# Audio downsampling, recurrent time mixing and top-two expert feed-forward

A Trainium2 kernel in raw Bass, and a series of changes to it. Each change is traced through the code, then its result is given.

`tokens_to_experts` handles 32 sequences as 16 pairs in a software pipeline of five steps, driven by `rounds`: a filter by matmuls, a layer norm, a decaying weighted average over time, a projection with residual, and the choice of two of eight experts per token. For the average, ScalarE copies keys into `kpad` and values into `v`, VectorE scans a running maximum into `pp` and the weighted sums into `sa` and `sb_`, and Pool fills column 0 of `kpad` and `e2sv` with the state before the first token. `experts` then gathers each expert's tokens and weights and runs the two feed-forward matmuls. Every engine has its own instruction stream, and counted semaphores such as `pads`, `seeded`, `kr_taken`, `diffs` and `state` order them. `Pair.at` turns a pair's number into the count to wait for.

## The inputs

The reference program's inputs, by name, type and shape:

~~~text
x: float32 [32, 750, 256]
L0_tok_h0: float32 [8]
L0_attn_Wk: float32 [256, 256]
L0_attn_Wr: float32 [256, 256]
L0_attn_Wo: float32 [256, 256]
L0_attn_time_decay: float32 [256]
L0_attn_time_first: float32 [256]
L0_ffn_router_w: float32 [256, 8]
L0_ffn_router_b: float32 [8]
L0_ffn_W1: float32 [8, 256, 1024]
L0_ffn_b1: float32 [8, 1024]
L0_ffn_W2: float32 [8, 1024, 256]
L0_ffn_b2: float32 [8, 256]
~~~

## The kernel

This version passes the check below. Parts that the changes do not touch are left out, as marked.

~~~python
from contextlib import ExitStack
import concourse.bass as bass
from concourse import mybir
ALU = mybir.AluOpType
ACT = mybir.ActivationFunctionType
F32 = mybir.dt.float32
F32R = mybir.dt.float32r
BF16 = mybir.dt.bfloat16
I32 = mybir.dt.int32
U32 = mybir.dt.uint32
AX = mybir.AxisListType
P = 128
B, T_IN, C = 32, 750, 256
TAPS = 8
T_MID = (T_IN + TAPS - 1) // 2
T = (T_MID + TAPS - 1) // 2
LEFT = TAPS - 2
NTOK = B * T
PAIRS = B // 2
HC = C // P
SEQ = 2 * HC
TP = T + 1
REST = T - P
K_FIRST = (4 * (P - 1) + 4) // P
K_REST = -(-(T_IN - (4 * P - 3 * LEFT)) // P)
STARTS = [P * n for n in range(K_FIRST)] + [T_IN - P * (K_REST - n) for n in range(K_REST)]
NKI = len(STARTS)
assert K_FIRST * P > 4 * (P - 1) + 3 and STARTS[K_FIRST] <= 4 * P - 3 * LEFT
KM, NKM = 126, 3
PAIR_TOK = 2 * T
E, FF = 8, 1024
FC = FF // P
TS = 384
R = TS // P
NT = (2 * NTOK + E * (TS - 1)) // TS
MAXT = NTOK // TS
REG = NTOK + TS
NC = NT + 1
ROW = C + 3
LIST = E * REG + TS
NOGRP = E * REG // R
WROW = 2 * FF + FC * C + FC
W2AT, B1AT = 2 * FF, 2 * FF + FC * C
NEG = -1e38
EPS = 1e-5
EMAX = 2.0 ** 54
CAP = 2.0 ** 55
SEED = 2.0 ** -26
BAND1, BAND2 = 2 * P + 2 * KM + LEFT, 4 * KM + 2 * T
TAP0 = P + 2 * (KM - 1)
TAPR = LEFT + KM - 1 + 2 * KM
ROW1, ROW2 = BAND1 + 2 * (KM - 1), BAND2 + KM - 1
class Pair:
    def __init__(self, g, s):
        self.g, self.s = g, s
    def at(self, per_pair, more=0):
        return self.g * (2 * per_pair) + (per_pair * self.s + more)
    def first(self):
        return isinstance(self.g, int) and self.g == 0 and self.s == 0
    def last(self):
        return isinstance(self.g, int) and 2 * self.g + self.s == PAIRS - 1
    def slot_at(self, per_use, more=0):
        return self.g * per_use + more
STEPS = 5
class Tables:
    def __init__(self, nc, ctx):
        def sb(name, shape, dt=F32):
            return ctx.enter_context(nc.sbuf_tensor(name, shape, dt))
        self.jcol_i, self.jcol = sb("jcol_i", [P, NC], I32), sb("jcol", [P, NC])
        self.lim_i = sb("lim_i", [P, MAXT], I32)
        self.part_i, self.part = sb("part_i", [P, R + 1], I32), sb("part", [P, R + 1])
        self.ej = sb("ej", [P, NC])
        self.table = sb("table", [P, NC, 3], U32)
        self.ident = sb("ident", [P, P])
def rounds(eng, body, until=PAIRS):
    def pairs(i):
        return [Pair((i - lag) // 2, (i - lag) % 2) if 0 <= i - lag < PAIRS else None for lag in range(STEPS)]
    ahead = STEPS // 2 + 1
    for i in range(2 * ahead):
        body(*pairs(i))
    with eng.Fori(1, until // 2 - ahead + 1) as n:
        for s in range(2):
            body(*(Pair(n + (ahead - 1 - (lag + 1 - s) // 2), (s - lag) % 2) for lag in range(STEPS)))
    for i in range(until, PAIRS + STEPS - 1):
        body(*pairs(i))
def tokens_to_experts(nc, x, taps, taps_down, wkT, wrT, woT, decay, first, rw, rb, out, rows, lists, tables):
    ctx = ExitStack()
    def sb(name, shape, dt=F32):
        return ctx.enter_context(nc.sbuf_tensor(name, shape, dt))
    def ps(name, n=1):
        return ctx.enter_context(nc.psum_tensor(name, [P, 512 * n], F32))
    def sem(name):
        return ctx.enter_context(nc.semaphore(name))
    with ctx:
        wk, wr, wo = sb("wk", [P, HC, C]), sb("wr", [P, HC, C]), sb("wo", [P, HC, C])
        rws, rbs = sb("rws", [P, HC, E]), sb("rbs", [P, E])
        dec, u = sb("dec", [P, HC]), sb("u", [P, HC])
        w, nw = sb("w", [P, HC]), sb("nw", [P, HC])
        wseq = sb("wseq", [P, SEQ, TP])
        diag = sb("diag", [P, P], I32)
        band1, band2 = sb("band1", [P, BAND1]), sb("band2", [P, BAND2])
        ident = tables.ident
        before, ones = sb("before", [P, P], BF16), sb("ones", [P, P], BF16)
        filt = sb("filt", [P, K_FIRST, P])
        filt_rest = sb("filt_rest", [P, K_REST, 2, P])
        eid_i, eid = sb("eid_i", [P, E], I32), sb("eid", [P, E])
        reg_i = sb("reg_i", [P, E], I32)
        ends = sb("region_ends", [P, E])
        tok_i, tok = sb("tok_i", [P, 4], I32), sb("tok", [P, 3])
        c_eps, c_pow, c_neg = sb("c_eps", [P, 3]), sb("c_pow", [P, 3]), sb("c_neg", [P, 3])
        c_seed, c_zero = sb("c_seed", [P, SEQ, 1]), sb("c_zero", [P, SEQ, 1])
        zrow, nobody = sb("zrow", [P, R * C]), sb("nobody", [P, LIST // P], U32)
        xin = sb("xin", [P, 2, 2, NKI, C])
        h = sb("h", [P, 3 * PAIRS, C])
        st1, st2 = sb("st1", [P, 3, 6]), sb("st2", [P, 3, 6])
        mv1, mv2 = sb("mv1", [P, 3, 2]), sb("mv2", [P, 3, 2])
        ve1, rs1, mr1, nb1 = (sb(n, [P, 3]) for n in ("ve1", "rs1", "mr1", "nb1"))
        ve2, rs2, mr2, nb2 = (sb(n, [P, 3]) for n in ("ve2", "rs2", "mr2", "nb2"))
        xn = sb("xn", [P, 3, C])
        xnT = sb("xnT", [P, HC, PAIR_TOK])
        kpad = sb("kpad", [P, 2, SEQ, TP])
        v, er = sb("v", [P, 2, SEQ, T]), sb("er", [P, SEQ * T])
        pp = sb("pp", [P, SEQ, TP])
        dl = sb("dl", [P, SEQ, T])
        dist = sb("dist", [P, 2, SEQ, T])
        es, e2sv = sb("es", [P, 2, SEQ, TP]), sb("e2sv", [P, SEQ, TP])
        e1s, e2s = es[:, 0], es[:, 1]
        ey = sb("ey", [P, SEQ, T])
        sa, sb_ = sb("sa", [P, SEQ, TP]), sb("sbb", [P, SEQ, TP])
        t2, num = sb("t2", [P, SEQ, T]), sb("num", [P, SEQ * T])
        div = sb("div", [P, 2, SEQ * T])
        lnd, inv = sb("lnd", [P, 2, SEQ * T]), sb("inv", [P, 2, SEQ * T])
        oT = sb("oT", [P, HC, 3 * P])
        h1 = sb("h1", [P, 2, 3, C])
        xs = sb("xs", [P, 2, 3, ROW])
        x2T = sb("x2T", [P, HC, 3 * P])
        lg, eq, cand, oh1, lg2, cand2, oh2, place, pl1 = (
            sb(n, [P, 3, E]) for n in ("lg", "eq", "cand", "oh1", "lg2", "cand2", "oh2", "place", "pl1"))
        sel = sb("sel", [P, 3, E], BF16)
        m1, m2, i1, i2, dm, ed, ed1 = (sb(n, [P, 3]) for n in ("m1", "m2", "i1", "i2", "dm", "ed", "ed1"))
        slots, tid = sb("slots", [P, 2, 6], U32), sb("tid", [P, 2, 3], U32)
        jcol_i, jcol, lim_i, part_i, part = tables.jcol_i, tables.jcol, tables.lim_i, tables.part_i, tables.part
        ej, table, e_no = tables.ej, tables.table, eid
        cnt, nts, ends_t, start_t, onesE = (sb(n, [P, E]) for n in ("cnt", "nts", "ends_t", "start_t", "onesE"))
        grp_e = sb("grp_e", [P, E])
        more = sb("more", [P, E, MAXT])
        past, oh, pick = (sb(n, [P, NC, E]) for n in ("past", "oh", "pick"))
        ecl, grp, live, idx_f = (sb(n, [P, NC]) for n in ("ecl", "grp", "live", "idx_f"))
        conv_ps, wo_ps, kr_ps = ps("conv_ps", 2), ps("wo_ps", 2), [ps("kr_ps0"), ps("kr_ps1")]
        tp_ps, cnt_ps = ps("tp_ps"), ps("cnt_ps")
        x2_ps = tp_ps[:, 0:3 * P], wo_ps[:, 512:512 + 3 * P]
        lg_ps = cnt_ps[:, 0:24].rearrange("p (t e) -> p t e", e=E)
# ... lines 153 to 156 left out
        iotas, consts, bands, filt_done, ready = sem("iotas"), sem("consts"), sem("bands"), sem("filt_done"), sem("ready")
        setup_act, pads = sem("setup_act"), sem("pads")
        seeded = sem("seeded")
        x_loaded = [sem("x_loaded0"), sem("x_loaded1")]
        h1_stored = [sem("h1_stored0"), sem("h1_stored1")]
# ... lines 162 to 174 left out
        def tile_of_h(q, t):
            return h[:, bass.ds(q.at(3, t), 1), :].rearrange("p a c -> p (a c)")
        block = ctx.enter_context(nc.Block())
        @block.sync
        def _(sp):
# ... lines 180 to 183 left out
            def end_of_waits():
                sp.sem_inc(sp_seen, 1)
# ... lines 186 to 197 left out
            load(Pair(0, 1))
            sp.wait_ge(pads, 2)
            sp.dma_start(lists.rearrange("(p n) a -> p (n a)", p=P), nobody[:, :]).then_inc(zeroed, 16)
            sp.dma_start(rows[NTOK:NTOK + 1, :], zrow[0:1, 0:ROW]).then_inc(zeroed, 16)
            sp.dma_start(out[NTOK:NTOK + TS, :].rearrange("(p r) c -> p (r c)", p=P),
                         zrow[:, :]).then_inc(zeroed, 16)
            def put(q, dst, src, done):
                seq = dst[bass.ds(q.at(PAIR_TOK), PAIR_TOK), :].rearrange("(b t) c -> b t c", b=2)
                sp.dma_start(seq[:, 0:P, :].rearrange("b t c -> t b c"), src[:, q.s, 0:2, :]).then_inc(done[q.s], 16)
                for b in range(2):
                    sp.dma_start(seq[b, P:T, :], src[b * REST:(b + 1) * REST, q.s, 2, :]).then_inc(done[q.s], 16)
            def body(p0, p1, p2, p3, p4):
                if p3:
                    sp.wait_ge(ln2, p3.at(N_LN2, 1))
                    end_of_waits()
                    put(p3, out, h1, h1_stored)
                if p4:
                    sp.wait_ge(route, p4.at(N_ROUTE, 21))
                    end_of_waits()
                    put(p4, rows, xs, rows_stored)
                if p0 and not (isinstance(p0.g, int) and p0.g == PAIRS // 2 - 1):
                    load(Pair(p0.g + 1, p0.s))
            rounds(sp, body, PAIRS - 2)
            sp.wait_ge(zeroed, 48)
            for s in range(2):
                sp.wait_ge(h1_stored[s], 48 * (PAIRS // 2))
                sp.wait_ge(rows_stored[s], 48 * (PAIRS // 2))
                sp.wait_ge(listed[s], 96 * (PAIRS // 2))
        @block.gpsimd
        def _(pool):
            pool.iota(diag[:, :], [[1, P]], base=0, channel_multiplier=-1).then_inc(iotas, 1)
            pool.iota(eid_i[:, :], [[1, E]], base=0, channel_multiplier=0).then_inc(iotas, 1)
            pool.iota(reg_i[:, :], [[REG, E]], base=0, channel_multiplier=0).then_inc(iotas, 1)
            pool.iota(tok_i[:, 0:2], [[T, 2]], base=0, channel_multiplier=1).then_inc(iotas, 1)
            pool.iota(tok_i[:, 2:4], [[P - REST, 2]], base=P, channel_multiplier=1).then_inc(iotas, 1)
            pool.iota(jcol_i[:, :], [[1, NC]], base=0, channel_multiplier=0).then_inc(iotas, 1)
            pool.iota(lim_i[:, :], [[TS, MAXT]], base=0, channel_multiplier=0).then_inc(iotas, 1)
            pool.iota(part_i[:, 0:R], [[1, R]], base=0, channel_multiplier=R).then_inc(iotas, 1)
            pool.iota(part_i[:, R:R + 1], [[0, 1]], base=0, channel_multiplier=1).then_inc(iotas, 1)
            pool.memset(zrow[:, :], 0.0).then_inc(pads, 1)
            pool.memset(nobody[:, :], NTOK).then_inc(pads, 1)
            pool.memset(c_eps[:, :], EPS).then_inc(pads, 1)
            pool.memset(c_pow[:, :], -0.5).then_inc(pads, 1)
            pool.memset(c_neg[:, :], -1.0).then_inc(pads, 1)
            pool.memset(es[:, 0, :, 0:1], 0.0).then_inc(pads, 1)
            pool.memset(es[:, 1, :, 0:1], SEED).then_inc(pads, 1)
            pool.memset(c_seed[:, :, :], SEED).then_inc(pads, 1)
            pool.memset(c_zero[:, :, :], 0.0).then_inc(pads, 1)
            pool.wait_ge(pads, 9)
            def rstd(q, stats, n, mv, ve, rs, mr, nb, done):
                pool.wait_ge(stats, q.at(n, n))
                pool.wait_ge(done, q.at(N_RSTD))
                pool.tensor_tensor(ve[:, :], mv[:, :, 1], c_eps[:, :], ALU.add).then_inc(done, 1)
                pool.wait_ge(done, q.at(N_RSTD, 1))
                pool.tensor_tensor(rs[:, :], ve[:, :], c_pow[:, :], ALU.pow).then_inc(done, 1)
                pool.wait_ge(done, q.at(N_RSTD, 2))
                pool.tensor_tensor(mr[:, :], mv[:, :, 0], rs[:, :], ALU.mult).then_inc(done, 1)
                pool.wait_ge(done, q.at(N_RSTD, 3))
                pool.tensor_tensor(nb[:, :], mr[:, :], c_neg[:, :], ALU.mult).then_inc(done, 1)
            def body(p0, p1, p2, p3, p4):
                if p2:
                    pool.wait_ge(kr_taken, p2.at(4, 2))
                    pool.tensor_tensor(kpad[:, p2.s, :, 0:1], kpad[:, p2.s, :, 1:2], c_zero[:, :, :], ALU.add).then_inc(seeded, 1)
                    pool.wait_ge(kr_taken, p2.at(4, 4))
                    pool.wait_ge(state, p2.at(N_STATE))
                    pool.tensor_tensor(e2sv[:, :, 0:1], v[:, p2.s, :, 0:1], c_seed[:, :, :], ALU.mult).then_inc(seeded, 1)
                if p3:
                    rstd(p3, ln2, N_LN2, mv2, ve2, rs2, mr2, nb2, rstd2)
                if p0:
                    pool.wait_ge(xn_ready, p0.at(3))
                    rstd(p0, ln1, N_LN1, mv1, ve1, rs1, mr1, nb1, rstd1)
                if p4:
                    pool.wait_ge(route, p4.at(N_ROUTE, 24))
                    pool.sem_inc(slots_seen, 1)
                    for c in range(6):
                        pool.indirect_dma_start(lists, bass.IndirectOffsetOnAxis(slots[:, p4.s, c:c + 1], 0),
                                                tid[:, p4.s, c % 3:c % 3 + 1], None).then_inc(listed[p4.s], 16)
            pool.wait_ge(zeroed, 48)
            rounds(pool, body)
        @block.scalar
        def _(act):
            act.preload_act_table_set("natural_log_exp_and_others")
            act.wait_ge(params, 32)
            act.activation(nw[:, :], dec[:, :], ACT.Exp).then_inc(setup_act, 1)
            act.wait_ge(consts, 11)
            def body(p0, p1, p2, p3, p4):
                if p2:
                    act.wait_ge(state, p2.at(N_STATE))
                    act.wait_ge(diffs, p2.at(N_DIFF, 2))
                    for n, (sign, bias) in enumerate(((1.0, nw), (-1.0, w))):
                        for k in range(HC):
                            a = slice(2 * k, 2 * k + 2)
                            act.activation(dist[:, n, a, :], dl[:, a, :], ACT.Relu, bias=bias[:, k:k + 1], scale=sign).then_inc(clamped, 1)
                    act.wait_ge(clamped, p2.at(4, 4))
                    act.activation(es[:, :, :, 1:TP], dist[:, :, :, :], ACT.Exp, scale=-1.0).then_inc(exps, 1)
                if p1:
                    act.wait_ge(kr_done, p1.at(4))
                    for k in range(HC):
                        act.wait_ge(t1_done, p1.at(HC, k + 1))
                        act.activation(xnT[:, k, :], kr_ps[k][:, 0:PAIR_TOK], ACT.Copy).then_inc(t1_taken, 1)
                if p2:
                    for k in range(HC):
                        a = slice(2 * k, 2 * k + 2)
                        act.activation(ey[:, a, :], dl[:, a, :], ACT.Exp, bias=u[:, k:k + 1]).then_inc(exps, 1)
                    act.wait_ge(kr_taken, p2.at(4, 4))
                    act.activation(er[:, :], v[:, p2.s].rearrange("p a t -> p (a t)"), ACT.Exp, scale=-1.0).then_inc(er_ready, 1)
                if p0:
# ... lines 305 to 311 left out
                def kr(j):
                    k = j % 2
                    dst = (kpad[:, p1.s, 2 * k:2 * k + 2, 1:TP], v[:, p1.s, 2 * k:2 * k + 2, :])[j // 2]
                    act.wait_ge(kr_done, p1.at(4, j + 1))
                    act.activation(dst, kr_ps[k][:, 0:PAIR_TOK].rearrange("p (b t) -> p b t", b=2), ACT.Copy).then_inc(kr_taken, 1)
# ... lines 317 to 397 left out
            def body(p0, p1, p2, p3, p4):
                if p0:
                    conv_first(p0)
                if p1:
                    pe.wait_ge(xn_ready, p1.at(3, 3))
                    pe.wait_ge(kr_taken, p1.at(4))
                    for k in range(HC):
                        transposes(xn, kr_ps[k], t1_done, k, True)
                if p3:
                    project(p3)
                if p0:
                    conv_rest(p0)
                if p1:
                    if p1.first():
                        pe.wait_ge(loaded, 16 * 5)
                    pe.wait_ge(t1_taken, p1.at(HC, HC))
                    kr(p1, 0)
                if p4:
                    ranks(p4)
                if p1:
                    kr(p1, 1)
                    kr(p1, 2)
                if p3:
                    pe.wait_ge(xn2_ready, p3.at(3, 3))
                    pe.wait_ge(ln2, p3.at(N_LN2, 1))
                    pe.wait_ge(t2T_taken, p3.at(HC))
                    for k in range(HC):
                        transposes(xs[:, p3.s], x2_ps[k], t2T_done, k, False)
                if p1:
                    kr(p1, 3)
                if p3:
                    pe.wait_ge(t2T_taken, p3.at(HC, HC))
                    pe.wait_ge(route, p3.at(N_ROUTE))
                    for t in range(3):
                        for k in range(HC):
                            last = pe.matmul(cnt_ps[:, t * E:(t + 1) * E], x2T[:, k, t * P:(t + 1) * P], rws[:, k, :],
                                             start=k == 0, stop=k == HC - 1)
                    last.then_inc(lg_done, 1)
            def ranks(q):
                pe.wait_ge(route, q.at(N_ROUTE, 13))
                flat = sel[:, :, :].rearrange("p t e -> p (t e)")
                pe.matmul(rank_ps[:, 2 * E:3 * E], ones[:, :], flat[:, 0:E], start=True, stop=False, skip_group_check=True)
                pe.matmul(rank_ps[:, E:3 * E], ones[:, :], flat[:, 0:2 * E], start=False, stop=False, skip_group_check=True)
                pe.matmul(rank_ps, before[:, :], flat, start=False, stop=True, skip_group_check=True)
                for t in range(3):
                    last = pe.matmul(tot_ps, ones[:, :], sel[:, t, :], start=t == 0, stop=t == 2)
                last.then_inc(rank_done, 1)
            rounds(pe, body)
        @block.vector
        def _(dve):
            dve.wait_ge(iotas, 5)
            dve.tensor_scalar(ident[:, :], diag[:, :], 0.0, None, ALU.is_equal).then_inc(consts, 1)
            dve.tensor_scalar(before[:, :], diag[:, :], 0.0, None, ALU.is_gt).then_inc(consts, 1)
            dve.memset(ones[:, :], 1.0).then_inc(consts, 1)
            dve.memset(wseq[:, :, :], 0.0).then_inc(consts, 1)
            dve.memset(filt_rest[:, :, :, :], 0.0).then_inc(consts, 1)
            dve.tensor_copy(eid[:, :], eid_i[:, :]).then_inc(consts, 1)
            dve.tensor_copy(ends[:, :], reg_i[:, :]).then_inc(consts, 1)
            dve.tensor_copy(tok[:, 0:2], tok_i[:, 0:2]).then_inc(consts, 1)
            dve.tensor_copy(tok[0:REST, 2:3], tok_i[0:REST, 2:3]).then_inc(consts, 1)
            dve.wait_ge(consts, 9)
            dve.tensor_scalar(tok[REST:P, 2:3], tok_i[REST:P, 2:3], float(T - REST), None, ALU.add).then_inc(consts, 1)
            dve.wait_ge(params, 32)
            dve.wait_ge(setup_act, 1)
            dve.tensor_scalar(w[:, :], nw[:, :], -1.0, None, ALU.mult).then_inc(consts, 1)
            dve.wait_ge(filt_done, 1)
            dve.tensor_copy(filt[:, :, :], conv_ps[:, 0:K_FIRST * P].rearrange("p (s t) -> p s t", t=P)).then_inc(ready, 1)
            rest = conv_ps[:, 512:512 + K_REST * REST].rearrange("p (s t) -> p s t", t=REST)
            for b in range(2):
                dve.tensor_copy(filt_rest[:, :, b, b * REST:(b + 1) * REST], rest).then_inc(ready, 1)
            dve.wait_ge(consts, 11)
            for k in range(HC):
                dve.tensor_scalar(wseq[:, 2 * k:2 * k + 2, :], wseq[:, 2 * k:2 * k + 2, :], w[:, k:k + 1], None, ALU.add).then_inc(consts, 1)
            dve.wait_ge(consts, 13)
            dve.memset(wseq[:, :, 0:1], -3e38).then_inc(consts, 1)
            dve.wait_ge(consts, 14)
            dve.wait_ge(pads, 9)
            dve.wait_ge(loaded, 16 * 5)
            def aggregate(q, st, mv, n, at, done):
                dve.wait_ge(done, q.at(n, at))
                dve.sem_inc(stats_seen, 1)
                for t in range(3):
                    dve.bn_aggr(mv[:, t, :], st[:, t, :]).then_inc(done, 1)
            def flat(a):
                return a[:, :, :].rearrange("p a t -> p (a t)")
            def body(p0, p1, p2, p3, p4):
                def route_to(k):
                    if p4:
                        while routed[0] < k:
                            router[routed[0]](p4)
                            routed[0] += 1
                routed = [0]
                if p2:
                    dve.wait_ge(kr_taken, p2.at(4, 2))
                    dve.wait_ge(seeded, p2.at(2, 1))
                    dve.wait_ge(diffs, p2.at(N_DIFF))
                    dve.tensor_tensor_scan(flat(pp), flat(wseq), kpad[:, p2.s].rearrange("p a t -> p (a t)"), NEG,
                                           ALU.add, ALU.max).then_inc(diffs, 1)
                route_to(1)
                if p2:
                    dve.wait_ge(clamped, p2.at(4))
                    dve.wait_ge(exps, p2.at(N_EXP))
                    dve.wait_ge(diffs, p2.at(N_DIFF, 1))
                    dve.tensor_tensor(dl[:, :, :], kpad[:, p2.s, :, 1:TP], pp[:, :, 0:T], ALU.subtract).then_inc(diffs, 1)
                route_to(2)
                if p3:
                    dve.wait_ge(inv_ready, p3.at(2, 2))
                    dve.wait_ge(wo_done, p3.at(1))
                    dve.tensor_tensor(num[:, :], num[:, :], inv[:, 0, :], ALU.mult).then_inc(o_ready, 1)
                    route_to(4)
                    dve.wait_ge(o_ready, p3.at(N_OUT, 1))
                    for n, (a, o) in enumerate(((slice(0, P), oT[:, :, 0:2 * P]), (slice(P, T), oT[:, :, 2 * P:3 * P]))):
                        dve.tensor_tensor(o.rearrange("p k (b t) -> p k b t", b=2), *(
                            i.rearrange("p (k b t) -> p k b t", k=HC, b=2)[:, :, :, a] for i in (num[:, :], inv[:, 1, :])),
                            ALU.mult).then_inc(o_ready, 1)
                        route_to(5 + n)
                route_to(7)
                if p0:
                    dve.wait_ge(h_taken, p0.at(1, 1))
                    dve.wait_ge(ln1, p0.at(N_LN1))
                    dve.sem_inc(stats_seen, 1)
                    for t in range(3):
                        dve.bn_stats(st1[:, t, :], tile_of_h(p0, t)).then_inc(ln1, 1)
                        route_to(8 + t)
                    dve.wait_ge(rstd1, p0.at(N_RSTD))
                    aggregate(p0, st1, mv1, N_LN1, 3, ln1)
                route_to(11)
                if p2:
                    dve.wait_ge(exps, p2.at(N_EXP, 1))
                    dve.wait_ge(kr_taken, p2.at(4, 4))
                    dve.wait_ge(state, p2.at(N_STATE))
                    dve.tensor_tensor(e2sv[:, :, 1:TP], e2s[:, :, 1:TP], v[:, p2.s], ALU.mult).then_inc(state, 1)
                    route_to(12)
                    dve.tensor_tensor_scan(flat(sb_), e1s.rearrange("p a t -> p (a t)"), e2s.rearrange("p a t -> p (a t)"), 0.0,
                                           ALU.mult, ALU.add).then_inc(state, 1)
                    route_to(13)
                    dve.wait_ge(state, p2.at(N_STATE, 1))
                    dve.wait_ge(seeded, p2.at(2, 2))
                    dve.tensor_tensor_scan(flat(sa), e1s.rearrange("p a t -> p (a t)"), flat(e2sv), 0.0, ALU.mult, ALU.add).then_inc(state, 1)
                route_to(14)
                if p3:
                    dve.wait_ge(wo_done, p3.at(1, 1))
                    dve.wait_ge(h1_stored[p3.s], p3.slot_at(48))
                    dve.wait_ge(xn2_ready, p3.at(3))
                    dve.tensor_tensor(h1[:, p3.s], wo_ps[:, 0:3 * C].rearrange("p (t c) -> p t c", c=C),
                                      h[:, bass.ds(p3.at(3), 3), :], ALU.add).then_inc(ln2, 1)
                    route_to(15)
                    dve.wait_ge(ln2, p3.at(N_LN2, 1))
                    dve.wait_ge(rstd2, p3.at(N_RSTD))
                    for t in range(3):
                        dve.bn_stats(st2[:, t, :], h1[:, p3.s, t, :]).then_inc(ln2, 1)
                        route_to(16 + t)
                    aggregate(p3, st2, mv2, N_LN2, 4, ln2)
                route_to(18)
                if p2:
                    dve.wait_ge(exps, p2.at(N_EXP, 3))
                    dve.scalar_tensor_tensor(out=t2[:, :, :], in0=ey[:, :, :], scalar=CAP, in1=v[:, p2.s],
                                             op0=ALU.min, op1=ALU.mult).then_inc(state, 1)
                    route_to(20)
                    dve.wait_ge(inv_ready, p2.at(2))
                    dve.wait_ge(state, p2.at(N_STATE, 2))
                    dve.scalar_tensor_tensor(out=div[:, 0, :].rearrange("p (a t) -> p a t", t=T), in0=ey[:, :, :], scalar=CAP,
                                             in1=sb_[:, :, 0:T], op0=ALU.min, op1=ALU.add).then_inc(state, 1)
                    route_to(22)
                    dve.wait_ge(state, p2.at(N_STATE, 4))
                    dve.wait_ge(o_ready, p2.at(N_OUT))
                    dve.tensor_tensor(num[:, :].rearrange("p (a t) -> p a t", t=T), t2[:, :, :], sa[:, :, 0:T], ALU.add).then_inc(state, 1)
                    route_to(23)
                    dve.wait_ge(er_ready, p2.at(1, 1))
                    dve.tensor_scalar(div[:, 1, :], er[:, :], EMAX, 1.0, ALU.min, ALU.add).then_inc(state, 1)
                route_to(N_ROUTE)
            def over_e(a):
                return a.unsqueeze(2).to_broadcast([P, 3, E])
            def over_t(a):
                return a.unsqueeze(1).to_broadcast([P, 3, E])
            def route_step(ins):
                ins.then_inc(route, 1)
            def after(q, k):
                dve.wait_ge(route, q.at(N_ROUTE, k))
# ... lines 577 to 580 left out
            def best(q):
                after(q, 1)
                route_step(dve.tensor_reduce(m1[:, :], lg[:, :, :], AX.X, ALU.max))
# ... lines 584 to 586 left out
            def best_numbers(q):
                after(q, 3)
                route_step(dve.scalar_tensor_tensor(out=cand[:, :, :], in0=eq[:, :, :], scalar=-float(E), in1=over_t(eid[:, :]),
                                                    op0=ALU.mult, op1=ALU.add))
            def first_number(q):
                after(q, 4)
# ... lines 593 to 596 left out
            def other_logits(q):
                after(q, 6)
                route_step(dve.scalar_tensor_tensor(out=lg2[:, :, :], in0=oh1[:, :, :], scalar=-3e38, in1=lg[:, :, :],
                                                    op0=ALU.mult, op1=ALU.add))
            def second(q):
                after(q, 7)
# ... lines 603 to 606 left out
            def second_numbers(q):
                after(q, 9)
                route_step(dve.scalar_tensor_tensor(out=cand2[:, :, :], in0=eq[:, :, :], scalar=-float(E), in1=over_t(eid[:, :]),
                                                    op0=ALU.mult, op1=ALU.add))
            def second_number(q):
                after(q, 10)
# ... lines 613 to 619 left out
            def difference(q):
                route_step(dve.tensor_tensor(dm[:, :], m2[:, :], m1[:, :], ALU.subtract))
# ... lines 622 to 637 left out
            def first_places(q):
                after(q, 18)
                route_step(dve.tensor_tensor(pl1[:, :, :], place[:, :, :], oh1[:, :, :], ALU.mult))
            def second_gate(q):
                after(q, 19)
                route_step(dve.tensor_tensor(xs[:, q.s, :, C + 1], ed[:, :], xs[:, q.s, :, C], ALU.mult))
            def second_places(q):
                route_step(dve.tensor_tensor(lg2[:, :, :], place[:, :, :], oh2[:, :, :], ALU.mult))
            def first_place(q):
                after(q, 20)
# ... lines 648 to 663 left out
            def over_tiles(a):
                return a.unsqueeze(1).to_broadcast([P, NC, E])
            def over_experts(a, n=NC):
                return a.unsqueeze(2).to_broadcast([P, n, E])
# ... lines 668 to 676 left out
            step(dve.tensor_copy(part[:, :], part_i[:, :]))
            step(dve.scalar_tensor_tensor(out=cnt[:, :], in0=e_no[:, :], scalar=-float(REG), in1=ends[:, :], op0=ALU.mult, op1=ALU.add))
            step(dve.tensor_tensor(more[:, :, :], cnt[:, :].unsqueeze(2).to_broadcast([P, E, MAXT]),
                                   lim_i[:, :].unsqueeze(1).to_broadcast([P, E, MAXT]), ALU.is_gt))
            step(dve.tensor_reduce(nts[:, :], more[:, :, :], AX.X, ALU.add))
            step(dve.tensor_tensor_scan(ends_t[:, :], onesE[:, :], nts[:, :], 0.0, ALU.mult, ALU.add))
            step(dve.tensor_tensor(start_t[:, :], ends_t[:, :], nts[:, :], ALU.subtract))
            step(dve.tensor_scalar(grp_e[:, :], e_no[:, :], float(REG // R), None, ALU.mult))
            step(dve.scalar_tensor_tensor(out=grp_e[:, :], in0=start_t[:, :], scalar=-float(P), in1=grp_e[:, :], op0=ALU.mult, op1=ALU.add))
            step(dve.tensor_tensor(past[:, :, :], over_experts(jcol[:, :]), over_tiles(ends_t[:, :]), ALU.is_ge))
            step(dve.tensor_reduce(ej[:, :], past[:, :, :], AX.X, ALU.add))
            step(dve.tensor_tensor(oh[:, :, :], over_tiles(e_no[:, :]), over_experts(ej[:, :]), ALU.is_equal))
            step(dve.tensor_tensor(pick[:, :, :], oh[:, :, :], over_tiles(grp_e[:, :]), ALU.mult))
            step(dve.tensor_reduce(grp[:, :], pick[:, :, :], AX.X, ALU.add))
            step(dve.scalar_tensor_tensor(out=grp[:, :], in0=jcol[:, :], scalar=float(P), in1=grp[:, :], op0=ALU.mult, op1=ALU.add))
            step(dve.tensor_scalar(live[:, :], ej[:, :], float(E), None, ALU.is_lt))
            step(dve.tensor_scalar(idx_f[:, :], grp[:, :], part[:, R:R + 1], -float(NOGRP), ALU.add, ALU.add))
            step(dve.tensor_tensor(idx_f[:, :], idx_f[:, :], live[:, :], ALU.mult))
            step(dve.tensor_scalar(table[:, :, 1], idx_f[:, :], float(NOGRP), None, ALU.add))
            step(dve.tensor_scalar(ecl[:, :], ej[:, :], float(E - 1), None, ALU.min))
            step(dve.tensor_copy(table[:, :, 2], ecl[:, :]))
            step(dve.tensor_scalar(table[:, :, 0], ecl[:, :], float(P), part[:, R:R + 1], ALU.mult, ALU.add))
def tiles(eng, first, body, last):
    first()
# ... lines 701 to 708 left out
def experts(nc, ew, b2, out, rows, lists, tables):
    ctx = ExitStack()
    def sb(name, shape, dt=F32):
        return ctx.enter_context(nc.sbuf_tensor(name, shape, dt))
    def ps(name):
        return ctx.enter_context(nc.psum_tensor(name, [P, 512], F32))
    def sem(name):
        return ctx.enter_context(nc.semaphore(name))
    with ctx:
# ... lines 718 to 738 left out
        N_MARK = 6
        PIECE = B1AT // FC
        ej, part, table, ident = tables.ej, tables.part, tables.table, tables.ident
        block = ctx.enter_context(nc.Block())
        def nxt(j):
            return Pair(j.g, 1) if j.s == 0 else Pair(j.g + 1, 0)
        def prev(j):
            return Pair(j.g - 1, 1) if j.s == 0 else Pair(j.g, 0)
# ... lines 747 to 749 left out
            def end_of_waits():
                pool.sem_inc(waits_over, 1)
            def gather_w(j):
                pool.indirect_dma_start(raw[:, j.s, :], None, ew, bass.IndirectOffsetOnAxis(idx[:, j.s, 0:1], 0)).then_inc(w_in[j.s], 16)
            def gather_tid(j):
                pool.indirect_dma_start(tid[:, j.s, :], None, groups, bass.IndirectOffsetOnAxis(idx[:, j.s, 1:2], 0)).then_inc(tid_in[j.s], 16)
# ... lines 756 to 761 left out
            def gather_b2(j):
                pool.indirect_dma_start(b2s[:, j.s, :], None, b2, bass.IndirectOffsetOnAxis(idx[:, j.s, 2:3], 0)).then_inc(b2_in[j.s], 16)
# ... lines 764 to 773 left out
            def body(j):
                after = Pair(j.g + 1, j.s)
                pool.wait_ge(idx_ready, after.at(1, 1))
                pool.wait_ge(wlo_done, j.at(FC, FC))
                pool.wait_ge(b1_done, j.at(1, 1))
                pool.wait_ge(marks, j.at(N_MARK, N_MARK))
                pool.wait_ge(x_in[j.s], j.slot_at(16 * R, 16 * R))
                end_of_waits()
                gather_w(after)
                gather_tid(after)
                pool.wait_ge(y_taken, j.at(R))
                end_of_waits()
                gather_b2(nxt(j))
                pool.wait_ge(xt_done, j.at(HC, HC))
                if not j.first():
                    send(prev(j))
                gather_x(after)
# ... lines 791 to 811 left out
            def w_high(j, k):
                act.activation(whi[:, j.s, k * PIECE:(k + 1) * PIECE], raw[:, j.s, k * PIECE:(k + 1) * PIECE], ACT.Copy).then_inc(whi_done, 1)
# ... lines 814 to 825 left out
            def body(j, more=True):
                n = nxt(j)
                for c in range(FC):
                    act.wait_ge(hp_done, j.at(FC, c + 1))
                    if c < 2:
                        act.wait_ge(hlo_done, j.at(FC))
                        act.wait_ge(b1_done, j.at(1, 1))
                    else:
                        act.wait_ge(hlo_done, j.at(FC, c - 1))
                    act.activation(hid[:, c % 2, :], hp[c % 2][:, 0:TS], ACT.Relu, bias=b1[:, j.s, c:c + 1]).then_inc(hid_done, 1)
                    if c == 1 and not j.first():
                        gated(prev(j))
                    if more:
                        if c == 0:
                            act.wait_ge(w_in[n.s], n.slot_at(16, 16))
                            act.wait_ge(acc_done, j.at(1))
                        w_high(n, c)
                        if c in (5, 6):
                            x_high(n, c - 5)
                if not more:
                    gated(j)
# ... lines 847 to 879 left out
            def body(j, more=True):
                if not j.first():
                    pe.wait_ge(wlo_done, j.at(FC, FC))
                pe.wait_ge(xlo_done, j.at(HC, HC))
                for c in range(FC):
                    if j.first():
                        pe.wait_ge(wlo_done, first_weights(c))
                    up(j, c)
                    if c >= 2:
                        down(j, c - 2)
                    if c == 4 and more:
                        transposes(nxt(j))
                if j.first():
                    pe.wait_ge(wlo_done, FC)
                down(j, FC - 2)
                down(j, FC - 1).then_inc(acc_done, 1)
            tiles(pe, lambda: transposes(Pair(0, 0)), body, lambda j: body(j, False))
        @block.vector
        def _(dve):
            def indices(j):
                dve.tensor_copy(idx[:, j.s, :].unsqueeze(1), table[:, bass.ds(j.at(1), 1), :]).then_inc(idx_ready, 1)
# ... lines 901 to 907 left out
            def bias(j):
                dve.tensor_copy(b1[:, j.s, :], raw[:, j.s, B1AT:WROW]).then_inc(b1_done, 1)
            def mark(j):
                def after(k):
                    dve.wait_ge(marks, j.at(N_MARK, k))
# ... lines 913 to 918 left out
                dve.scalar_tensor_tensor(out=gA[:, :], in0=xg[:, j.s, :, C + 2], scalar=e_j, in1=xg[:, j.s, :, C],
                                         op0=ALU.is_equal, op1=ALU.mult).then_inc(marks, 1)
                dve.scalar_tensor_tensor(out=gB[:, :], in0=xg[:, j.s, :, C + 2], scalar=e_j, in1=xg[:, j.s, :, C + 1],
                                         op0=ALU.not_equal, op1=ALU.mult).then_inc(marks, 1)
                after(1)
                dve.scalar_tensor_tensor(out=tk2[:, :], in0=tid[:, j.s, :], scalar=float(NTOK), in1=tk[:, :],
                                         op0=ALU.is_lt, op1=ALU.mult).then_inc(marks, 1)
                after(3)
                dve.tensor_tensor(gate[:, j.s, :], gA[:, :], gB[:, :], ALU.add).then_inc(marks, 1)
# ... lines 928 to 940 left out
            def body(j, more=True):
                n = nxt(j)
                for c in range(FC):
                    dve.wait_ge(hid_done, j.at(FC, c + 1))
                    if c < 4:
                        dve.wait_ge(acc_done, j.at(1))
                    else:
                        dve.wait_ge(hp_done, j.at(FC, c - 1))
                    dve.tensor_copy(hhi[:, c % 4, :], hid[:, c % 2, :]).then_inc(hhi_done, 1)
                    dve.wait_ge(hhi_done, j.at(FC, c + 1))
                    dve.tensor_tensor(hlo[:, c % 4, :], hid[:, c % 2, :], hhi[:, c % 4, :].bitcast(F32), ALU.subtract).then_inc(hlo_done, 1)
                    if more:
                        if c == 0:
                            dve.wait_ge(w_in[n.s], n.slot_at(16, 16))
                            bias(n)
                        w_low(n, c)
                        if c == 1:
                            dve.wait_ge(w_in[j.s], j.slot_at(16, 16))
                            dve.wait_ge(tid_in[j.s], j.slot_at(16, 16))
                            dve.wait_ge(b2_in[j.s], j.slot_at(16, 16))
                            indices(Pair(j.g + 1, j.s))
                        if c in (6, 7):
                            x_low(n, c - 6)
                        if c == 7:
                            if not j.first():
                                dve.wait_ge(y_ready, j.at(R))
                                dve.wait_ge(y_sent[n.s], prev(j).slot_at(16 * R, 16 * R))
                            mark(n)
                dve.wait_ge(acc_done, j.at(1, 1))
                dve.wait_ge(b2_in[j.s], j.slot_at(16, 16))
                dve.wait_ge(y_ready, prev(j).at(R) if not j.first() else 0)
                for r in range(R):
                    dve.tensor_tensor(ysum[:, j.s, r, :], acc[r][:, 0:C], b2s[:, j.s, :], ALU.add).then_inc(y_taken, 1)
            tiles(dve, first, body, lambda j: body(j, False))
def audio_tower(nc, x, taps, taps_down, wkT, wrT, woT, decay, first, rw, rb, ew, b2, out):
    rows = nc.dram_tensor("token_rows", (NTOK + 1, ROW), F32, kind="Internal").ap()
    lists = nc.dram_tensor("expert_lists", (LIST, 1), U32, kind="Internal").ap()
# ... lines 978 to 981 left out
def kernel(x, L0_tok_h0, L0_attn_Wk, L0_attn_Wr, L0_attn_Wo, L0_attn_time_decay, L0_attn_time_first,
# ... lines 983 to 986 left out
    def arr(a):
        return np.asarray(a)
# ... lines 989 to 1002 left out
    for name, a in ins.items():
        arrays[f"in_{name}"] = np.ascontiguousarray(a)
        args[name] = nc.dram_tensor(f"in_{name}", a.shape, mybir.dt.from_np(a.dtype), kind="ExternalInput").ap()
    out = nc.dram_tensor("out_rows", (NTOK + TS, C), F32, kind="ExternalOutput").ap()
# ... lines 1007 to 1010 left out
~~~

## The check

Each version is built for the chip and then run in the instruction-level simulator with its race detector on. The run must end, and the outputs must be finite and agree with the reference within bounds. A version can fail by a data race (a PSUM bank conflict among them), a semaphore race, a deadlock, NaN or inf, wrong values, a read of memory that it has not written, or a refusal by the build. The simulator fills memory that was never written with NaN and refuses most reads of bytes that still belong to an earlier tile.

## Change 1, to the kernel above

~~~diff
--- before.py
+++ after.py
@@ -471,7 +471,7 @@
             dve.wait_ge(consts, 13)
             dve.memset(wseq[:, :, 0:1], -3e38).then_inc(consts, 1)
             dve.wait_ge(consts, 14)
-            dve.wait_ge(pads, 9)
+            dve.wait_ge(pads, 7)
             dve.wait_ge(loaded, 16 * 5)
             def aggregate(q, st, mv, n, at, done):
                 dve.wait_ge(done, q.at(n, at))
~~~

The change lowers the count of `pads` for which the Vector engine waits before its main loop from 9 to 7. Two things are to be checked: whether a `pads` count of 7 proves that both `memset` writes to column 0 of `es` have landed, and whether every value that the Vector engine takes from `c_seed` and `c_zero` reaches it through a later wait on `seeded`.

Pool issues nine `memset` instructions that each add 1 to `pads`: `zrow`, `nobody`, `c_eps`, `c_pow`, `c_neg`, `es[:, 0, :, 0:1]`, `es[:, 1, :, 0:1]`, `c_seed`, `c_zero`. The writes to `es` are the sixth and seventh. The Trainium skill (GPSIMD Engine Reference) says that a core starts an instruction after finishing its share of the one before, and that an instruction completes when all eight cores are done. Neither the eighth nor the ninth can therefore complete ahead of the sixth or the seventh, and a count of 7 means that both halves of column 0 of `es` have landed.

`c_seed` and `c_zero` are inputs of two Pool instructions in `body`, behind Pool's own `pool.wait_ge(pads, 9)`. Their outputs are column 0 of `e2sv` and of `kpad`, and each adds 1 to `seeded`, two per pair. For pair i the Vector engine waits for 2i + 1 before the `pp` scan (`p2.at(2, 1)`) and for 2i + 2 before the `sa` scan (`p2.at(2, 2)`). Both constants reach it only in values that `seeded` has announced.

Verdict: it passes the check.

Result: the version passed the check.

## Change 2, to the kernel above

~~~diff
--- before.py
+++ after.py
@@ -45,7 +45,7 @@
 EPS = 1e-5
 EMAX = 2.0 ** 54
 CAP = 2.0 ** 55
-SEED = 2.0 ** -26
+BEFORE = -30.0
 BAND1, BAND2 = 2 * P + 2 * KM + LEFT, 4 * KM + 2 * T
 TAP0 = P + 2 * (KM - 1)
 TAPR = LEFT + KM - 1 + 2 * KM
@@ -108,7 +108,7 @@
         ends = sb("region_ends", [P, E])
         tok_i, tok = sb("tok_i", [P, 4], I32), sb("tok", [P, 3])
         c_eps, c_pow, c_neg = sb("c_eps", [P, 3]), sb("c_pow", [P, 3]), sb("c_neg", [P, 3])
-        c_seed, c_zero = sb("c_seed", [P, SEQ, 1]), sb("c_zero", [P, SEQ, 1])
+        c_one, c_before = sb("c_one", [P, SEQ, 1]), sb("c_before", [P, SEQ, 1])
         zrow, nobody = sb("zrow", [P, R * C]), sb("nobody", [P, LIST // P], U32)
         xin = sb("xin", [P, 2, 2, NKI, C])
         h = sb("h", [P, 3 * PAIRS, C])
@@ -240,9 +240,9 @@
             pool.memset(c_pow[:, :], -0.5).then_inc(pads, 1)
             pool.memset(c_neg[:, :], -1.0).then_inc(pads, 1)
             pool.memset(es[:, 0, :, 0:1], 0.0).then_inc(pads, 1)
-            pool.memset(es[:, 1, :, 0:1], SEED).then_inc(pads, 1)
-            pool.memset(c_seed[:, :, :], SEED).then_inc(pads, 1)
-            pool.memset(c_zero[:, :, :], 0.0).then_inc(pads, 1)
+            pool.memset(es[:, 1, :, 0:1], 1.0).then_inc(pads, 1)
+            pool.memset(c_one[:, :, :], 1.0).then_inc(pads, 1)
+            pool.memset(c_before[:, :, :], BEFORE).then_inc(pads, 1)
             pool.wait_ge(pads, 9)
             def rstd(q, stats, n, mv, ve, rs, mr, nb, done):
                 pool.wait_ge(stats, q.at(n, n))
@@ -257,10 +257,10 @@
             def body(p0, p1, p2, p3, p4):
                 if p2:
                     pool.wait_ge(kr_taken, p2.at(4, 2))
-                    pool.tensor_tensor(kpad[:, p2.s, :, 0:1], kpad[:, p2.s, :, 1:2], c_zero[:, :, :], ALU.add).then_inc(seeded, 1)
+                    pool.tensor_tensor(kpad[:, p2.s, :, 0:1], kpad[:, p2.s, :, 1:2], c_before[:, :, :], ALU.add).then_inc(seeded, 1)
                     pool.wait_ge(kr_taken, p2.at(4, 4))
                     pool.wait_ge(state, p2.at(N_STATE))
-                    pool.tensor_tensor(e2sv[:, :, 0:1], v[:, p2.s, :, 0:1], c_seed[:, :, :], ALU.mult).then_inc(seeded, 1)
+                    pool.tensor_tensor(e2sv[:, :, 0:1], v[:, p2.s, :, 0:1], c_one[:, :, :], ALU.mult).then_inc(seeded, 1)
                 if p3:
                     rstd(p3, ln2, N_LN2, mv2, ve2, rs2, mr2, nb2, rstd2)
                 if p0:
@@ -489,7 +489,7 @@
                 routed = [0]
                 if p2:
                     dve.wait_ge(kr_taken, p2.at(4, 2))
-                    dve.wait_ge(seeded, p2.at(2, 1))
+                    dve.wait_ge(seeded, p2.at(1, 1))
                     dve.wait_ge(diffs, p2.at(N_DIFF))
                     dve.tensor_tensor_scan(flat(pp), flat(wseq), kpad[:, p2.s].rearrange("p a t -> p (a t)"), NEG,
                                            ALU.add, ALU.max).then_inc(diffs, 1)
~~~

The change gives the state before the first token weight 1.0 at an exponent 30 below the first key, and alters the `seeded` wait before the `pp` scan to `p2.at(1, 1)`. Two things are to be checked: whether `ey`, limited by `CAP`, stays accurate with `dl` offset by `BEFORE`, and whether that wait proves column 0 of `kpad` written for the same pair in every round.

Column 0 of `kpad` becomes k0 - 30, and `wseq` is -3e38 there, so `pp` starts each sequence at k0 - 30 and `dl` is 30 at the first token. `ey` is exp(30 + u), which `CAP`, about e^38, limits only where u exceeds 8. The same limited factor multiplies `v` in `t2` and enters `div`, while `sa` holds v0 and `sb_` holds 1, so the quotient is v0 either way. The next `pp` is k0, since `w` is negative, and the offset is gone. This place holds.

Pool adds 1 to `seeded` after column 0 of `kpad` and 1 after column 0 of `e2sv`, so the `kpad` write of pair i is increment 2i + 1. `p2.at(1, 1)` is i + 1. Pair 0 waits for 1, which is right. Pair 1 waits for 2, which pair 0's two increments already supply. Pool's write into slot 1 and the `pp` scan are both released when `kr_taken` reaches 6, and `diffs` counts only Vector instructions. The scan reads column 0 of `kpad` unordered against Pool's write.

Verdict: it fails with a data race.

Result: the version failed with a data race.

~~~text
RaceCondition: Single-core race (core 0)
READ(kpad) without proper synchronization with prior op WRITE(kpad) which is Pool instruction #38, but this READ is only synchronized with Pool instructions through #33.
Prior Instruction I-409 :  PL TensorTensor wait:S[kr_taken]>=6 out=[dt.float32@kpad_set+772:[[1544, 128], [193, 4]]] in=[dt.float32@kpad_set+773:[[1544, 128], [193, 4]], dt.float32@c_before_set:[[4, 128], [1, 4]]] op=AluOpType.add  update:S[seeded]++1
[cut]
~~~

## Change 3, on top of change 1

~~~diff
--- before.py
+++ after.py
@@ -45,7 +45,7 @@
 EPS = 1e-5
 EMAX = 2.0 ** 54
 CAP = 2.0 ** 55
-SEED = 2.0 ** -26
+BEFORE = -30.0
 BAND1, BAND2 = 2 * P + 2 * KM + LEFT, 4 * KM + 2 * T
 TAP0 = P + 2 * (KM - 1)
 TAPR = LEFT + KM - 1 + 2 * KM
@@ -108,7 +108,7 @@
         ends = sb("region_ends", [P, E])
         tok_i, tok = sb("tok_i", [P, 4], I32), sb("tok", [P, 3])
         c_eps, c_pow, c_neg = sb("c_eps", [P, 3]), sb("c_pow", [P, 3]), sb("c_neg", [P, 3])
-        c_seed, c_zero = sb("c_seed", [P, SEQ, 1]), sb("c_zero", [P, SEQ, 1])
+        c_one, c_before = sb("c_one", [P, SEQ, 1]), sb("c_before", [P, SEQ, 1])
         zrow, nobody = sb("zrow", [P, R * C]), sb("nobody", [P, LIST // P], U32)
         xin = sb("xin", [P, 2, 2, NKI, C])
         h = sb("h", [P, 3 * PAIRS, C])
@@ -240,9 +240,9 @@
             pool.memset(c_pow[:, :], -0.5).then_inc(pads, 1)
             pool.memset(c_neg[:, :], -1.0).then_inc(pads, 1)
             pool.memset(es[:, 0, :, 0:1], 0.0).then_inc(pads, 1)
-            pool.memset(es[:, 1, :, 0:1], SEED).then_inc(pads, 1)
-            pool.memset(c_seed[:, :, :], SEED).then_inc(pads, 1)
-            pool.memset(c_zero[:, :, :], 0.0).then_inc(pads, 1)
+            pool.memset(es[:, 1, :, 0:1], 1.0).then_inc(pads, 1)
+            pool.memset(c_one[:, :, :], 1.0).then_inc(pads, 1)
+            pool.memset(c_before[:, :, :], BEFORE).then_inc(pads, 1)
             pool.wait_ge(pads, 9)
             def rstd(q, stats, n, mv, ve, rs, mr, nb, done):
                 pool.wait_ge(stats, q.at(n, n))
@@ -257,10 +257,10 @@
             def body(p0, p1, p2, p3, p4):
                 if p2:
                     pool.wait_ge(kr_taken, p2.at(4, 2))
-                    pool.tensor_tensor(kpad[:, p2.s, :, 0:1], kpad[:, p2.s, :, 1:2], c_zero[:, :, :], ALU.add).then_inc(seeded, 1)
+                    pool.tensor_tensor(kpad[:, p2.s, :, 0:1], kpad[:, p2.s, :, 1:2], c_before[:, :, :], ALU.add).then_inc(seeded, 1)
                     pool.wait_ge(kr_taken, p2.at(4, 4))
                     pool.wait_ge(state, p2.at(N_STATE))
-                    pool.tensor_tensor(e2sv[:, :, 0:1], v[:, p2.s, :, 0:1], c_seed[:, :, :], ALU.mult).then_inc(seeded, 1)
+                    pool.tensor_tensor(e2sv[:, :, 0:1], v[:, p2.s, :, 0:1], c_one[:, :, :], ALU.mult).then_inc(seeded, 1)
                 if p3:
                     rstd(p3, ln2, N_LN2, mv2, ve2, rs2, mr2, nb2, rstd2)
                 if p0:
~~~

The change replaces the `SEED` weight of the state before the first token by weight 1.0 and a key lowered by `BEFORE`, with all waits unchanged. Two things are to be checked: whether `pp`, `es`, `e2sv` and `ey` under `CAP` still yield the reference's first outputs, and whether the Vector engine's wait for 7 on `pads` still covers every constant that it reads directly.

Column 0 of `wseq` is -3e38, so `pp` opens each sequence at column 0 of `kpad`, k0 - 30, and `dl` is 30 at the first token. Column 0 of `es` gives `sb_` = 1, and `e2sv` gives `sa` = v0. `ey`, limited by `CAP` or not, enters `t2` and `div` alike: (ey + 1)·v0 / (ey + 1) is v0, the average of one token. For the second token `e1s` is exp(-(30 + nw)), below 1e-13, and `e2s` is 1, because `w` is negative. In fp32 the state is then v0 with weight 1, as without an earlier state.

The `es` memsets are the sixth and seventh increments of `pads`; `c_one` and `c_before` are the eighth and ninth. By the Trainium skill (GPSIMD Engine Reference) each core finishes its share before the next instruction, and completion needs all eight cores, so 7 covers both halves of `es`. Pool reads the two constants after its own `pool.wait_ge(pads, 9)`, and their results reach the scans through `p2.at(2, 1)` and `p2.at(2, 2)` on `seeded`.

Verdict: it passes the check.

Result: the version passed the check.

## Change 4, on top of change 3

~~~diff
--- before.py
+++ after.py
@@ -471,7 +471,7 @@
             dve.wait_ge(consts, 13)
             dve.memset(wseq[:, :, 0:1], -3e38).then_inc(consts, 1)
             dve.wait_ge(consts, 14)
-            dve.wait_ge(pads, 7)
+            dve.wait_ge(pads, 9)
             dve.wait_ge(loaded, 16 * 5)
             def aggregate(q, st, mv, n, at, done):
                 dve.wait_ge(done, q.at(n, at))
@@ -532,7 +532,6 @@
                                            ALU.mult, ALU.add).then_inc(state, 1)
                     route_to(13)
                     dve.wait_ge(state, p2.at(N_STATE, 1))
-                    dve.wait_ge(seeded, p2.at(2, 2))
                     dve.tensor_tensor_scan(flat(sa), e1s.rearrange("p a t -> p (a t)"), flat(e2sv), 0.0, ALU.mult, ALU.add).then_inc(state, 1)
                 route_to(14)
                 if p3:
~~~

The change raises the Vector engine's wait on `pads` from 7 to 9 and removes its wait on `seeded` before the scan into `sa`. Two things are to be checked: whether the remaining waits order Pool's write of column 0 of `e2sv` before that scan reads it, and whether `pads` reaches 9 without Pool needing anything from the Vector engine.

The `sa` scan reads `flat(e2sv)`, 4 sequences of 193 columns. Vector writes columns `1:TP`; Pool writes column 0 and with that raises `seeded` from 2i + 1 to 2i + 2. For pair 0 Pool's write is released by `kr_taken` at 4 and `state` at 0. Before the scan, Vector has waited for `seeded` at 1, which covers Pool's stream only up to its `kpad` write, and for `kr_taken` at 4 and `exps`, which ScalarE raises. `dve.wait_ge(state, p2.at(N_STATE, 1))` counts Vector's own multiply.

The `rstd1` wait in the same round is `p0.at(N_RSTD)` with p0 = pair 2. It covers pairs 0 and 1, whose `rstd` calls stand before this `e2sv` write in Pool's stream. Nothing that Vector waited for includes the write of column 0, so the scan reads `e2sv` in a race with Pool.

As to `pads`, Pool issues nine `iota` and nine `memset` instructions before its first wait, `pool.wait_ge(pads, 9)`, so the count reaches 9 without Vector. That place holds, and the check fails on `e2sv`.

Verdict: it fails with a data race.

Result: the version failed with a data race.

~~~text
RaceCondition: Single-core race (core 0)
READ(e2sv) without proper synchronization with prior op WRITE(e2sv) which is Pool instruction #33, but this READ is only synchronized with Pool instructions through #32.
Prior Instruction I-397 :  PL TensorTensor wait:S[state]>=0 out=[dt.float32@e2sv_set:[[772, 128], [193, 4]]] in=[dt.float32@v_set:[[1536, 128], [192, 4]], dt.float32@c_one_set:[[4, 128], [1, 4]]] op=AluOpType.mult  update:S[seeded]++1
[cut]
~~~

## Change 5, on top of change 3

~~~diff
--- before.py
+++ after.py
@@ -471,7 +471,7 @@
             dve.wait_ge(consts, 13)
             dve.memset(wseq[:, :, 0:1], -3e38).then_inc(consts, 1)
             dve.wait_ge(consts, 14)
-            dve.wait_ge(pads, 7)
+            dve.wait_ge(pads, 9)
             dve.wait_ge(loaded, 16 * 5)
             def aggregate(q, st, mv, n, at, done):
                 dve.wait_ge(done, q.at(n, at))
@@ -489,7 +489,6 @@
                 routed = [0]
                 if p2:
                     dve.wait_ge(kr_taken, p2.at(4, 2))
-                    dve.wait_ge(seeded, p2.at(2, 1))
                     dve.wait_ge(diffs, p2.at(N_DIFF))
                     dve.tensor_tensor_scan(flat(pp), flat(wseq), kpad[:, p2.s].rearrange("p a t -> p (a t)"), NEG,
                                            ALU.add, ALU.max).then_inc(diffs, 1)
~~~

The change raises the Vector engine's wait on `pads` from 7 to 9 and removes its wait on `seeded` before the scan into `pp`. Two things are to be checked: whether `pads` reaches 9 without Pool depending on later Vector work, and whether the waits left on `kr_taken` and `diffs` order Pool's write of column 0 of `kpad` before the scan reads it.

Pool runs nine `iota` and nine `memset` instructions before its first wait, `pool.wait_ge(pads, 9)`. The nine increments of `pads` come from those memsets alone, so Vector's wait for 9 is met without any Vector work. This place holds.

The `pp` scan reads `kpad[:, p2.s]` whole, 4 sequences of 193 columns. ScalarE's first two `kr` copies fill columns `1:TP` and raise `kr_taken` to 2 for pair 0. Column 0 is written by Pool's `tensor_tensor`, which waits for the same `kr_taken` at 2 and then raises `seeded` to 1. `diffs` is raised by Vector's scan and subtraction only, and for pair 0 its wait is for 0.

So one event, `kr_taken` at 2, releases both the scan and Pool's write. Vector does not wait for the write, and Pool does not wait for the scan. The later `p2.at(2, 2)` wait comes only after the scan has read. When the scan goes first, it takes a column 0 not yet filled for pair 0, and Pool then writes `kpad` unordered against that read. This is a data race.

Verdict: it fails with a data race.

Result: the version failed with a data race.

~~~text
RaceCondition: Single-core race (core 0)
WRITE(kpad) without proper synchronization with prior op READ(kpad) which is DVE instruction #30, but this WRITE is only synchronized with DVE instructions through #29.
Prior Instruction I-2052 : DVE TensorScalarPtr wait:S[diffs]>=0 out=[dt.float32@pp_set:[[772, 128], [1, 772]]] in=[dt.float32@wseq_set:[[772, 128], [1, 772]], -100000000000000000000000000000000000000, dt.float32@kpad_set:[[1544, 128], [1, 772]]] op0=AluOpType.add reverse0=False op1=AluOpType.max reverse1=False apply_transpose=False is_tensor_scalar_addr=False is_scalar_tensor_tensor=True is_tensor_tensor_scan=True negate_second_output=False  update:S[diffs]++1
[cut]
~~~

## Change 6, to the kernel above

~~~diff
--- before.py
+++ after.py
@@ -471,7 +471,7 @@
             dve.wait_ge(consts, 13)
             dve.memset(wseq[:, :, 0:1], -3e38).then_inc(consts, 1)
             dve.wait_ge(consts, 14)
-            dve.wait_ge(pads, 9)
+            dve.wait_ge(pads, 8)
             dve.wait_ge(loaded, 16 * 5)
             def aggregate(q, st, mv, n, at, done):
                 dve.wait_ge(done, q.at(n, at))
~~~

The change lowers the count of `pads` for which the Vector engine waits before its main loop from 9 to 8. Two things are to be checked: whether the Vector engine depends on the `memset` of `c_zero` only through values that `seeded` announces, and whether a `pads` count of 8 proves that column 0 of `es` is written in both halves.

`c_zero` is the ninth `memset` on `pads`, and Pool adds it to `kpad[:, p2.s, :, 1:2]` to fill column 0 of `kpad`. That instruction stands behind Pool's own `pool.wait_ge(pads, 9)`, so Pool reads the constant after it has landed. The result raises `seeded` to 2i + 1 for pair i, and Vector waits for exactly that, `p2.at(2, 1)`, before the `pp` scan reads the column. The subtraction into `dl` takes columns `1:TP`. Vector's dependence on `c_zero` therefore runs through `seeded`.

The memsets of `es[:, 0, :, 0:1]` and `es[:, 1, :, 0:1]` are the sixth and seventh, and `c_seed` is the eighth. The Trainium skill (GPSIMD Engine Reference) says that a core takes up an instruction after its share of the previous one, and that completion needs all eight cores. The ninth memset thus cannot be counted before the sixth or seventh, and a count of 8 proves the first eight complete. Column 0 of both halves is written before `e1s` and `e2s` enter the scans.

Verdict: it passes the check.

Result: the version passed the check.
